# A change to a kernel

A Trainium2 kernel in raw Bass. Each change is traced through the code before it is run; then its result is given, and at the end why.

## The inputs

From the reference program:

~~~python
kernel_name = 'mk_xattn_ffn_d1_seqx_r4_f7578e'
_drawn_inputs = setup_inputs
def setup_inputs(seed: int=0):
    np.random.seed(seed)
    _w = jnp.asarray
    def _rec_inputs():
        import jax
        import jax.numpy as jnp
        _rk = jax.random.key(seed)
        x = 7.22e-05 + 1 * jax.random.normal(jax.random.fold_in(_rk, 1), (4, 512, 512), jnp.float32)
        _lenS = 512 - jax.random.randint(jax.random.fold_in(_rk, 7), (4,), 0, max(1, 512 // 4) + 1, jnp.int32)
        _lenS2 = 512 - jax.random.randint(jax.random.fold_in(_rk, 8), (4,), 0, max(1, 512 // 4) + 1, jnp.int32)
        _ctx_2048P = jax.random.normal(jax.random.fold_in(_rk, 11), (4, 16, 512), jnp.float32)
        _ctx_2048c = jax.random.dirichlet(jax.random.fold_in(_rk, 511), 0.3 * jnp.ones((16,), jnp.float32), (4, 512))
        _ctx_2048t = jnp.einsum('bsk,bkd->bsd', _ctx_2048c, _ctx_2048P)
        _ctx_2048t = _ctx_2048t * jax.lax.rsqrt(jnp.mean(jnp.square(_ctx_2048t)) + 1e-12) * 0.953939
        ctx_2048 = 4.13588e-05 + 0.999923 * (_ctx_2048t + 0.3 * jax.random.normal(jax.random.fold_in(_rk, 611), (4, 512, 512), jnp.float32))
        return (x, ctx_2048)
    x, ctx_2048 = _rec_inputs()
    def _L0_xattn_setup():
        import jax, jax.numpy as jnp
        import numpy as np
        N_HEAD = 8
        ALPHA = 5.0
        EPS = 1e-12
        def _l2norm(x, axis):
            n = jnp.sqrt(jnp.sum(x * x, axis=axis, keepdims=True))
            return x / jnp.maximum(n, EPS)
        key = jax.random.key(seed)
        kq, kk, kv = jax.random.split(key, 3)
        B, D, T = (4, 256, 512)
        q = jax.random.normal(kq, (B, D, T), dtype=jnp.float32)
        k = jax.random.normal(kk, (B, D, T), dtype=jnp.float32)
        v = jax.random.normal(kv, (B, D, T), dtype=jnp.float32)
        return {'q': q, 'k': k, 'v': v}
    _L0_xattn_all = _L0_xattn_setup()
    _L0_xattn_in = {k: v for k, v in _L0_xattn_all.items() if k in ()}
    del _L0_xattn_all
    def _L0_ffn_setup():
        import jax, jax.numpy as jnp
        import numpy as np
        B, T, D, E, H = (4, 512, 512, 4, 2048)
        TOPK = 2
        CAPACITY_FACTOR = 1
        key = jax.random.key(seed)
        k0, k1, k2, k3 = jax.random.split(key, 4)
        x = jax.random.normal(k0, (B, T, D), dtype=jnp.float32)
        Wg = jax.random.normal(k1, (D, E), dtype=jnp.float32) * 0.02
        bg = jnp.zeros((E,), dtype=jnp.float32)
        W1 = jax.random.normal(k2, (E, D, H), dtype=jnp.float32) * (1.0 / np.sqrt(D))
        W2 = jax.random.normal(k3, (E, H, D), dtype=jnp.float32) * (1.0 / np.sqrt(H))
        return {'x': x, 'Wg': Wg, 'bg': bg, 'W1': W1, 'W2': W2}
    _L0_ffn_all = _L0_ffn_setup()
    _L0_ffn_in = {k: v for k, v in _L0_ffn_all.items() if k in ('Wg', 'bg', 'W1', 'W2')}
    del _L0_ffn_all
    return {'x': x, 'ctx_2048': ctx_2048, 'L0_ffn_Wg': _L0_ffn_in['Wg'], 'L0_ffn_bg': _L0_ffn_in['bg'], 'L0_ffn_W1': _L0_ffn_in['W1'], 'L0_ffn_W2': _L0_ffn_in['W2']}
def setup_inputs(seed=0):
    import zlib
    import numpy as np
    out = dict(_drawn_inputs(seed))
    spreads = {'L0_ffn_bg': (0.0, 0.1)}
    factors = {}
    for name, (base, spread) in spreads.items():
        noise = np.random.default_rng([zlib.crc32(name.encode()), seed]).standard_normal(out[name].shape)
        drawn = base * np.exp(spread * noise) if base else spread * noise
        out[name] = jnp.asarray(drawn.astype(out[name].dtype))
    for name, factor in factors.items():
        out[name] = (out[name] * factor).astype(out[name].dtype)
    return out
~~~

## The kernel

This version passes the check below. Parts that the changes do not touch are left out, as marked.

~~~python
from contextlib import ExitStack
import concourse.bass as bass
from concourse import mybir
F32 = mybir.dt.float32
F32R = mybir.dt.float32r
BF16 = mybir.dt.bfloat16
U32 = mybir.dt.uint32
ALU = mybir.AluOpType
ACT = mybir.ActivationFunctionType
AX_X = mybir.AxisListType.X
P = 128
B, S, D = 4, 512, 512
HEADS = 8
DH = S // HEADS
ALPHA = 5.0
NORM_EPS2 = 1e-24
LN_EPS = 1e-5
N_TOK = B * S
UNITS = N_TOK // P
TT = D // P
E, H = 4, 2048
CAP = N_TOK // E
ST = CAP // P
KD = D // P
MT = H // P
CHUNK_M = 2
CHUNKS = MT // CHUNK_M
RAW_BUFS, SPLIT_BUFS = 2, 4
AHEAD = 2
XT_AT = 10
FIND_AT = 8
CW = CHUNK_M * P
HALF = KD * CW
KEY_LO, KEY_RANGE, WAYS, ROUNDS = -32.0, 64.0, 32, 6
KEY_MAX, KEY_MIN, KEY_BEND, KEY_SQUEEZE = 16.64, -87.3, 15.0, 8.0
KEY_OUT = -128.0
NO_SLOT = 4096.0
SIGNS = 2 * CAP
QUARTERS = 4
PAY = 5
NO_TOKEN = 2.0 * N_TOK
EARLY = UNITS - 2
C_IDENT, C_BEFORE, C_ONES, C_BLOCK, C_IOTA = (P * n for n in range(5))
C_KVEC = 5 * P
C_PICK = C_KVEC + 1
C_TOK = C_PICK + E
C_TIE = C_TOK + 2 * UNITS
C_SELF = C_TIE + E * E
C_RESET = C_SELF + E * E
C_ALL = C_RESET + E * 2 * UNITS
# ... lines 51 to 68 left out
def xattn_moe_kernel(nc, x, ctx_in, Wg, bg, W1, W2, consts, out):
    x_rows = x.rearrange("b s d -> (b s) d")
    c_rows = ctx_in.rearrange("b s d -> (b s) d")
    out_rows = out.rearrange("b s d -> (b s) d")
    x2n_dram = nc.dram_tensor("x2n_dram", (N_TOK, D), F32, kind="Internal").ap()
    with ExitStack() as stack:
        def sem(name):
            return stack.enter_context(nc.semaphore(name))
        def keep(name, shape, dt=F32):
            return stack.enter_context(nc.sbuf_tensor(name, shape, dt))
        cst = keep("cst", [P, C_ALL])
        wg = keep("wg", [P, KD, E])
        bgb = keep("bgb", [P, E])
        raw = [keep(f"raw{n}", [P, 2 * HALF]) for n in range(RAW_BUFS)]
        w_hi = [keep(f"w_hi{n}", [P, 2 * HALF], F32R) for n in range(AHEAD)]
        w_lo = [keep(f"w_lo{n}", [P, 2 * HALF], F32R) for n in range(AHEAD)]
# ... lines 85 to 137 left out
        with ExitStack() as phase:
            def att(name, shape, dt=F32):
                return phase.enter_context(nc.sbuf_tensor(name, shape, dt))
# ... lines 141 to 147 left out
            q_f = att("q_f", [P, D])
            q_hi = [att(f"q_hi{n}", [P, D], F32R) for n in range(2)]
            q_lo = [att(f"q_lo{n}", [P, D], F32R) for n in range(2)]
            v_t = [att(f"v_t{n}", [P, TT, 4, DH]) for n in range(2)]
            prob = [[att(f"prob{h}{n}", [P, D]) for n in range(TT)] for h in range(2)]
            o_sb = att("o_sb", [P, D])
            p_sum = att("p_sum", [P, D])
            p_inv = att("p_inv", [P, D])
            o_norm = att("o_norm", [P, D])
            x2n = [att(f"x2n{n}", [P, D]) for n in range(2)]
            x2n_t = att("x2n_t", [P, KD, P])
# ... lines 159 to 173 left out
        with ExitStack() as phase:
            def ffn(name, shape, dt=F32):
                return phase.enter_context(nc.sbuf_tensor(name, shape, dt))
# ... lines 177 to 184 left out
        four = stack.enter_context(nc.psum_tensor("four", [P, 4, 512], F32))
        two = [stack.enter_context(nc.psum_tensor(f"two{n}", [P, 512], F32)) for n in range(2)]
        bank_t = stack.enter_context(nc.psum_tensor("bank_t", [P, 512], F32))
        bank_m = stack.enter_context(nc.psum_tensor("bank_m", [P, 512], F32))
        s_ps, o_ps = four, two
# ... lines 190 to 192 left out
        cst_in = sem("cst_in")
        wg_in = sem("wg_in")
        bg_in = sem("bg_in")
        bf_done = sem("bf_done")
        x_in = [sem(f"x_in{n}") for n in range(2)]
        c_in = [sem(f"c_in{n}") for n in range(2)]
        v_ones = sem("v_ones")
        power_set = sem("power_set")
        bn_done = sem("bn_done")
        mv_done = sem("mv_done")
# ... lines 203 to 207 left out
        csq_done = sem("csq_done")
        xsq_done = sem("xsq_done")
# ... lines 210 to 217 left out
        rq_ready = sem("rq_ready")
        q_done = sem("q_done")
        qhi_done = sem("qhi_done")
        q_split = sem("q_split")
        v_ready = sem("v_ready")
        v_taken = sem("v_taken")
        scores_ready = sem("scores_ready")
        exp_done = sem("exp_done")
        pv_done = sem("pv_done")
        sum_taken = sem("sum_taken")
        o_taken = [sem(f"o_taken{h}") for h in range(2)]
        inv_done = sem("inv_done")
        on_done = sem("on_done")
        x2_done = sem("x2_done")
# ... lines 232 to 235 left out
        x2n_done = sem("x2n_done")
# ... lines 237 to 248 left out
        thr_done = sem("thr_done")
# ... lines 250 to 265 left out
        wlo_done = sem("wlo_done")
# ... lines 267 to 278 left out
        def number(u):
            return 2 * u[0] + u[1]
        def after(u):
            return (u[0], 1) if u[1] == 0 else (u[0] + 1, 0)
        def before(u):
            return (u[0], 0) if u[1] == 1 else (u[0] - 1, 1)
        def run_units(engine, unit):
            last = UNITS // 2 - 1
            unit((0, 0), 0, 3)
            unit((0, 1), 1, 3)
            unit((1, 0), 2, 3)
            with engine.Fori(1, last - 1) as h:
                unit((h, 1), 3, 3)
                unit((h + 1, 0), 3, 3)
            unit((last - 1, 1), 3, 2)
            unit((last, 0), 3, 1)
            unit((last, 1), 3, 0)
# ... lines 296 to 303 left out
        def _(sp):
# ... lines 305 to 324 left out
            load_c((0, 1))
            sp.dma_start(bgb[:, :], bg.rearrange("(a e) -> a e", a=1).broadcast_to([P, E])).then_inc(bg_in, 16)
            def store_unit(u):
                n = number(u)
                sp.wait_ge(x2_done, n + 1)
                sp.dma_start(out_rows[bass.ds(n * P, P), :].rearrange("p (a d) -> p a d", a=1),
                             x_all[:, bass.ds(n, 1), :]).then_inc(x2_stored, 16)
                sp.wait_ge(x2n_done, n + 1)
                sp.dma_start(x2n_dram[bass.ds(n * P, P), :], x2n[u[1]][:, :]).then_inc(x2n_stored[u[1]], 16)
            def load_next(u):
                n = number(u)
                sp.wait_ge(xn_done, n - 1)
                load_x(u)
                sp.wait_ge(k_split, n - 1)
                sp.wait_ge(v_ready, n - 1)
                load_c(u)
            load_next((1, 0))
            load_next((1, 1))
            for c in range(RAW_BUFS):
                load_chunk(0, c)
            load_next((2, 0))
            store_unit((0, 0))
            end = UNITS // 2 - 1
            with sp.Fori(2, end) as h:
                load_next((h, 1))
                store_unit((h - 2, 1))
                load_next((h + 1, 0))
                store_unit((h - 1, 0))
            load_next((end, 1))
            for u in ((end - 2, 1), (end - 1, 0), (end - 1, 1), (end, 0), (end, 1)):
                store_unit(u)
            def expert(e, last):
                for c in range(CHUNKS):
                    k = c + RAW_BUFS
                    if last and k >= CHUNKS:
                        break
                    sp.wait_ge(wlo_done, e * CHUNKS + c + 1)
                    load_chunk(e if k < CHUNKS else e + 1, k % CHUNKS)
            run_experts(sp, expert)
            sp.wait_ge(x2_stored, 16 * UNITS)
            for n in range(2):
                sp.wait_ge(x2n_stored[n], 16 * UNITS // 2)
            sp.wait_ge(scattered, 16 * ST * E)
        @block.gpsimd
        def _(pool):
            def inv_sqrt(dst, src, n):
                return nc.gpsimd.tensor_tensor(dst, src, power[:, 0:n], ALU.pow)
            nc.gpsimd.memset(power[:, :], -0.5).then_inc(power_set, 1)
            for n in range(2):
                nc.gpsimd.memset(v_t[n][:, :, 1:3, :], 1.0).then_inc(v_ones, 1)
            pool.wait_ge(power_set, 1)
            def prepare(u):
                pool.wait_ge(var_done, number(u) + 1)
                inv_sqrt(rstd[:, :], var_e[:, :], 1).then_inc(rstd_done, 1)
            def query_norms(u):
                pool.wait_ge(ssq_floor, number(u) + 1)
                inv_sqrt(rnorm[u[1]][:, 1, :, :].rearrange("p t h -> p (t h)"), ss_max[:, 8:16], 8
                         ).then_inc(rq_done, 1)
            def key_norms(u):
                pool.wait_ge(ssk_floor, number(u) + 1)
                inv_sqrt(rnorm[u[1]][:, 0, :, :].rearrange("p t h -> p (t h)"), ss_max[:, 0:8], 8
                         ).then_inc(rk_done, 1)
            def key_remainders(u):
                n = number(u)
                pool.wait_ge(khi_done, n + 1)
                nc.gpsimd.tensor_tensor(k_lo[u[1]][:, :], c_sb[u[1]][:, :], k_hi[u[1]][:, :].bitcast(F32),
                                        ALU.subtract).then_inc(k_split, 1)
                pool.wait_ge(k_split, n + 1)
            def finish(u):
                n = number(u)
                pool.wait_ge(var2_done, n + 1)
                inv_sqrt(rstd2[:, :], var2_e[:, :], 1).then_inc(rstd2_done, 1)
            prepare((0, 0))
            prepare((0, 1))
            nc.gpsimd.memset(x_got[:, :, :], 0.0).then_inc(got_clear, 1)
            query_norms((0, 0))
            key_remainders((0, 0))
            key_norms((0, 0))
            key_remainders((0, 1))
            query_norms((0, 1))
            prepare((1, 0))
            nc.gpsimd.memset(o_got[:, :, :], 0.0).then_inc(got_clear, 1)
            def first_low(c):
                pool.wait_ge(whi_done, c + 1)
                nc.gpsimd.tensor_tensor(w_lo[c][:, :], raw[c][:, :], w_hi[c][:, :].bitcast(F32), ALU.subtract
                                        ).then_inc(wlo_done, 1)
            def unit(u, behind, ahead):
                if not ahead:
                    pool.wait_ge(x2n_done, number(u) - 1)
                    for c in range(AHEAD):
                        first_low(c)
                if ahead:
                    if behind:
                        pool.wait_ge(exp_done, TT * number(u))
                    key_norms(after(u))
                if ahead > 1:
                    key_remainders(after(after(u)))
                    query_norms(after(after(u)))
                if behind:
                    finish(before(u))
                if ahead > 2:
                    prepare(after(after(after(u))))
            run_units(pool, unit)
            finish((UNITS // 2 - 1, 1))
            pool.wait_ge(logit_done, UNITS)
            pool.wait_ge(x2_stored, 16 * UNITS)
            for n in range(2):
                pool.wait_ge(x2n_stored[n], 16 * UNITS // 2)
            pool.wait_ge(got_clear, 2)
            def gather_x(e):
                pool.wait_ge(idx_done, e + 1)
                for t in range(ST):
                    nc.gpsimd.indirect_dma_start(
# ... lines 438 to 458 left out
        def _(act):
            def square_queries(u, reused):
                n = number(u)
                act.wait_ge(xt_done, n + 1)
                if reused:
                    act.wait_ge(ssq_done, n)
                nc.scalar.activation(x_sq[:, :], bank_m[:, :], ACT.Square).then_inc(xsq_done, 1)
            def take_v(u, behind):
                n = number(u)
                act.wait_ge(v_ready, n + 1)
                if behind > 1:
                    act.wait_ge(pv_done, TT * (n - 1))
                nc.scalar.activation(v_t[u[1]][:, :, 0:4:3, :],
                                     bank_t[:, :].rearrange("p (t h d) -> p t h d", t=TT, h=2),
                                     ACT.Copy).then_inc(v_taken, 1)
                if behind:
                    act.wait_ge(ssk_done, n)
                nc.scalar.activation(c_sq[:, :], bank_t[:, :], ACT.Square).then_inc(csq_done, 1)
            def round_keys(u, reused):
                n = number(u)
                act.wait_ge(c_in[u[1]], 16 * (u[0] + 1))
                if reused:
                    act.wait_ge(scores_ready, TT * (n - 1))
                nc.scalar.activation(k_hi[u[1]][:, :], c_sb[u[1]][:, :], ACT.Copy).then_inc(khi_done, 1)
            def exponentials(u, t, reused):
                g = TT * number(u) + t
                act.wait_ge(scores_ready, g + 1)
                if reused:
                    act.wait_ge(pv_done, g - TT + 1)
                for h in range(2):
                    last = nc.scalar.activation(prob[h][t][:, :], s_ps[:, 2 * (t % 2) + h, :], ACT.Exp,
                                                scale=rnorm[u[1]][:, 0, t, h:h + 1])
                last.then_inc(exp_done, 1)
            def take_o(u, reused):
                n = number(u)
                act.wait_ge(pv_done, TT * (n + 1))
                if reused:
                    act.wait_ge(on_done, n)
                nc.scalar.activation(p_sum[0:DH, :], o_ps[0][DH:P, :], ACT.Copy)
                nc.scalar.activation(o_sb[0:DH, :], o_ps[0][0:DH, :], ACT.Copy).then_inc(o_taken[0], 1)
                nc.scalar.activation(p_sum[DH:P, :], o_ps[1][0:DH, :], ACT.Copy).then_inc(sum_taken, 1)
                nc.scalar.activation(o_sb[DH:P, :], o_ps[1][DH:P, :], ACT.Copy).then_inc(o_taken[1], 1)
            def take_x2t(u):
                act.wait_ge(x2t_ready, number(u) + 1)
                nc.scalar.activation(x2n_t[:, :, :], bank_t[:, :].rearrange("p (k t) -> p k t", k=KD),
                                     ACT.Copy).then_inc(x2t_taken, 1)
            def split_hi(e, c):
                act.wait_ge(raw_in[c % RAW_BUFS], 32 * ((CHUNKS // RAW_BUFS) * e + c // RAW_BUFS + 1))
                nc.scalar.activation(w_hi[c % SPLIT_BUFS][:, :], raw[c % RAW_BUFS][:, :], ACT.Copy
                                     ).then_inc(whi_done, 1)
            round_keys((0, 0), False)
            act.wait_ge(v_ones, 2)
            square_queries((0, 0), False)
            take_v((0, 0), 0)
            square_queries((0, 1), True)
            round_keys((0, 1), False)
            act.wait_ge(rk_done, 1)
            exponentials((0, 0), 0, False)
            exponentials((0, 0), 1, False)
            def unit(u, behind, ahead):
                exponentials(u, 2, behind > 0)
                if ahead:
                    take_v(after(u), behind + 1)
                exponentials(u, 3, behind > 0)
                if behind > 1:
                    take_x2t(before(before(u)))
                if ahead > 1:
                    square_queries(after(after(u)), True)
                    round_keys(after(after(u)), True)
                if ahead:
                    act.wait_ge(rk_done, number(u) + 2)
                    exponentials(after(u), 0, True)
                    exponentials(after(u), 1, True)
                if ahead in (1, 2):
                    split_hi(0, 2 - ahead)
                take_o(u, behind > 0)
            run_units(act, unit)
            take_x2t((UNITS // 2 - 1, 0))
            act.wait_ge(key_set, 1)
            nc.scalar.activation(key_w[:, 0:EARLY, :, :], key[:, 0:EARLY, :].unsqueeze(3)
                                 .broadcast_to([P, EARLY, E, WAYS]), ACT.Copy).then_inc(key_done, 1)
            def count_signs(r):
                act.wait_ge(thr_done, r + 1)
                nc.scalar.activation(junk_a[:, :], four_flat[:, 0:SIGNS], ACT.Sign, scale=-1.0, bias=thr[:, 0:1],
                                     accum_out=excess[:, :]).then_inc(signs_done, 1)
# ... lines 544 to 555 left out
            def expert(e, last):
                for m in range(MT):
                    n = MT * e + m
                    act.wait_ge(z_ready, n + 1)
                    nc.scalar.activation(h_f[m % 2][:, :], z_ps[m % 2][:, :], ACT.Gelu)
                    nc.scalar.activation(h_hi[m % 2][:, :], z_ps[m % 2][:, :], ACT.Gelu).then_inc(gelu_done, 1)
                    if m % CHUNK_M == 0:
                        c = m // CHUNK_M + AHEAD
                        if c < CHUNKS:
                            split_hi(e, c)
                        elif not last:
                            split_hi(e + 1, c - CHUNKS)
            run_experts(act, expert)
        @block.vector
        def _(dve):
            def statistics(u):
                n = number(u)
                dve.wait_ge(x_in[u[1]], 16 * (u[0] + 1))
                nc.vector.bn_stats(stats[:, :], x_all[:, bass.ds(n, 1), :].rearrange("p a d -> p (a d)")
                                   ).then_inc(bn_done, 1)
                dve.wait_ge(bn_done, n + 1)
                nc.vector.memset(pad[:, :], 0.0)
                nc.vector.bn_aggr(mv[:, :], stats[:, :]).then_inc(mv_done, 1)
                dve.wait_ge(mv_done, n + 1)
                nc.vector.tensor_scalar(var_e[:, :], mv[:, 1:2], LN_EPS, None, ALU.add).then_inc(var_done, 1)
# ... lines 581 to 601 left out
            def take_logits(u):
                n = number(u)
                dve.wait_ge(logit_ready, n + 1)
                nc.vector.tensor_tensor(logits[:, bass.ds(n, 1), :].rearrange("p a e -> p (a e)"),
                                        bank_t[:, 0:E], bgb[:, :], ALU.add).then_inc(logit_done, 1)
# ... lines 607 to 619 left out
            def widen_queries(u):
                dve.wait_ge(rq_done, number(u) + 1)
                nc.vector.tensor_copy(wide_q[:, :, :, :], rnorm[u[1]][:, 1, :, :].unsqueeze(3)
                                      .broadcast_to([P, TT, 2, DH])).then_inc(wq_done, 1)
            def invert_sums(u):
                n = number(u)
                dve.wait_ge(sum_taken, n + 1)
                nc.vector.reciprocal(p_inv[:, :], p_sum[:, :]).then_inc(inv_done, 1)
            def residual(u):
                n = number(u)
                xu = x_all[:, bass.ds(n, 1), :].rearrange("p a d -> p (a d)")
                dve.wait_ge(o_taken[1], n + 1)
                dve.wait_ge(inv_done, n + 1)
                nc.vector.tensor_tensor(o_norm[:, :], o_sb[:, :], p_inv[:, :], ALU.mult).then_inc(on_done, 1)
                dve.wait_ge(on_done, n + 1)
                nc.vector.tensor_tensor(xu, xu, o_norm[:, :], ALU.add).then_inc(x2_done, 1)
            def statistics_x2(u):
                n = number(u)
                xu = x_all[:, bass.ds(n, 1), :].rearrange("p a d -> p (a d)")
                dve.wait_ge(x2_done, n + 1)
                nc.vector.memset(pad[:, :], 0.0)
                nc.vector.bn_stats(stats2[:, :], xu).then_inc(bn2_done, 1)
                dve.wait_ge(bn2_done, n + 1)
                nc.vector.memset(pad2[:, :], 0.0)
                nc.vector.bn_aggr(mv2[:, :], stats2[:, :]).then_inc(mv2_done, 1)
                dve.wait_ge(mv2_done, n + 1)
                nc.vector.tensor_scalar(var2_e[:, :], mv2[:, 1:2], LN_EPS, None, ALU.add).then_inc(var2_done, 1)
            def normalize_x2(u, reused):
                n = number(u)
                xu = x_all[:, bass.ds(n, 1), :].rearrange("p a d -> p (a d)")
                dve.wait_ge(rstd2_done, n + 1)
                if reused:
                    dve.wait_ge(x2n_stored[u[1]], 16 * u[0])
                nc.vector.tensor_scalar(x2n[u[1]][:, :], xu, mv2[:, 0:1], rstd2[:, 0:1], ALU.subtract, ALU.mult
                                        ).then_inc(x2n_done, 1)
# ... lines 655 to 665 left out
            nc.vector.tensor_copy(ones_b[:, :], cst[:, C_ONES:C_ONES + P]).then_inc(bf_done, 1)
            nc.vector.tensor_copy(block_b[:, :], cst[:, C_BLOCK:C_BLOCK + P]).then_inc(bf_done, 1)
            for n in range(2):
                nc.vector.tensor_copy(parts[:, :, :, n], cst[:, C_TOK + n * UNITS:C_TOK + (n + 1) * UNITS]
                                      .unsqueeze(1).broadcast_to([P, E, UNITS])).then_inc(bf_done, 1)
            sum_query_squares((0, 1))
            statistics((1, 0))
            widen_queries((0, 1))
            def unit(u, behind, ahead):
                if ahead:
                    queries(after(u), after(after(u)) if ahead > 1 else None)
                    sum_key_squares(after(u))
                if behind:
                    invert_sums(before(u))
                if ahead > 1:
                    sum_query_squares(after(after(u)))
                if behind:
                    residual(before(u))
                    statistics_x2(before(u))
                if ahead > 2:
                    statistics(after(after(after(u))))
                if behind:
                    normalize_x2(before(u), behind > 2)
                if ahead > 1:
                    widen_queries(after(after(u)))
                if behind > 1:
                    take_logits(before(before(u)))
            run_units(dve, unit)
            end = (UNITS // 2 - 1, 1)
            done = [0]
# ... lines 696 to 744 left out
            nc.vector.tensor_scalar(thr[:, :], cst[:, C_KVEC:C_KVEC + 1], width, KEY_LO, ALU.mult, ALU.add
                                    ).then_inc(thr_done, 1)
            invert_sums(end)
            take_logits(before(end))
            residual(end)
            statistics_x2(end)
            normalize_x2(end, True)
            early = EARLY * P
            dve.wait_ge(key_t, 1)
            dve.wait_ge(thr_done, 1)
            link(nc.vector.tensor_scalar(junk[:, 0:early - SIGNS], four_flat[:, SIGNS:early], thr[:, 0:1], None,
                                         ALU.is_ge, ALU.add, accum_out=count0[:, :]))
# ... lines 757 to 764 left out
            def part(n):
                return parts[:, :, :, n].rearrange("p e t -> p t e")
# ... lines 767 to 902 left out
            for e in range(1, E):
                payload(e)
            dve.wait_ge(prob_done, 1)
            nc.vector.memset(credit[:, :], 0.0).then_inc(y_done, ST)
            def expert(e, last):
                for m in range(MT):
                    dve.wait_ge(gelu_done, MT * e + m + 1)
                    nc.vector.tensor_tensor(h_lo[m % 2][:, :], h_f[m % 2][:, :], h_hi[m % 2][:, :].bitcast(F32),
                                            ALU.subtract).then_inc(h_split, 1)
                    if m % CHUNK_M == 0:
                        c = m // CHUNK_M + AHEAD
# ... lines 914 to 933 left out
        def _(pe):
            def transpose_queries(u):
                pe.wait_ge(xn_done, number(u) + 1)
                for t in range(TT):
                    last = nc.tensor.transpose(bank_m[:, t * P:(t + 1) * P], x_norm[:, t * P:(t + 1) * P], ident)
                last.then_inc(xt_done, 1)
            def values(u):
                pe.wait_ge(c_in[u[1]], 16 * (u[0] + 1))
                for t in range(TT):
                    last = nc.tensor.transpose(bank_t[:, t * P:(t + 1) * P], c_sb[u[1]][:, t * P:(t + 1) * P],
                                               ident)
                last.then_inc(v_ready, 1)
            def spread_queries(u):
                pe.wait_ge(wq_done, number(u) + 1)
                for t in range(TT):
                    last = nc.tensor.transpose(bank_m[:, t * P:(t + 1) * P],
                                               wide_q[:, t, :, :].rearrange("p h d -> p (h d)"), ident)
                last.then_inc(rq_ready, 1)
            def scores(u, t, reused):
                if reused:
                    pe.wait_ge(exp_done, TT * number(u) + t - 1)
                keys = slice(t * P, (t + 1) * P)
                terms = ((k_hi, q_hi), (k_hi, q_lo), (k_lo, q_hi))
                for n, (k_part, q_part) in enumerate(terms):
                    for h in range(2):
                        ch = slice(DH * h, DH * (h + 1))
                        last = nc.tensor.matmul(s_ps[:, 2 * (t % 2) + h, :], k_part[u[1]][ch, keys],
                                                q_part[u[1]][ch, :], start=(n == 0), stop=(n == len(terms) - 1))
                last.then_inc(scores_ready, 1)
            def weighted_values(u, t, reused=False):
                pe.wait_ge(exp_done, TT * number(u) + t + 1)
                for h in range(2):
                    if reused:
                        pe.wait_ge(o_taken[h], number(u))
                    last = nc.tensor.matmul(o_ps[h][:, :], v_t[u[1]][:, t, 2 * h:2 * h + 2, :]
                                            .rearrange("p a d -> p (a d)"), prob[h][t][:, :],
                                            start=(t == 0), stop=(t == TT - 1))
                last.then_inc(pv_done, 1)
            def transpose_x2(u):
                pe.wait_ge(x2n_done, number(u) + 1)
                for k in range(KD):
                    last = nc.tensor.transpose(bank_t[:, k * P:(k + 1) * P], x2n[u[1]][:, k * P:(k + 1) * P],
                                               ident)
                last.then_inc(x2t_ready, 1)
            def router_logits(u):
                pe.wait_ge(x2t_taken, number(u) + 1)
                for k in range(KD):
                    last = nc.tensor.matmul(bank_t[:, 0:E], x2n_t[:, k, :], wg[:, k, :],
                                            start=(k == 0), stop=(k == KD - 1))
                last.then_inc(logit_ready, 1)
            pe.wait_ge(ident_in, 16)
            transpose_queries((0, 0))
            values((0, 0))
            spread_queries((0, 0))
            pe.wait_ge(qhi_done, 1)
            transpose_queries((0, 1))
            pe.wait_ge(q_split, 1)
# ... lines 991 to 993 left out
            def unit(u, behind, ahead):
                n = number(u)
                if behind == 2:
                    pe.wait_ge(wg_in, 16)
                    pe.wait_ge(bf_done, 5)
                scores(u, 2, True)
                scores(u, 3, True)
                if ahead:
                    if behind > 2:
                        pe.wait_ge(logit_done, n - 2)
                    else:
                        pe.wait_ge(csq_done, n + 1)
                    values(after(u))
                    spread_queries(after(u))
                pe.wait_ge(v_taken, n + 1)
                weighted_values(u, 0, behind > 0)
                weighted_values(u, 1)
                if behind > 1:
                    if ahead:
                        pe.wait_ge(csq_done, n + 2)
                    else:
                        pe.wait_ge(logit_done, n - 2)
                    transpose_x2(before(before(u)))
                if ahead > 1:
                    pe.wait_ge(qhi_done, n + 2)
                    transpose_queries(after(after(u)))
                if ahead:
                    pe.wait_ge(q_split, n + 2)
                    pe.wait_ge(k_split, n + 2)
                    scores(after(u), 0, True)
                    scores(after(u), 1, True)
                if behind > 1:
                    router_logits(before(before(u)))
                weighted_values(u, 2)
                weighted_values(u, 3)
            run_units(pe, unit)
            end = (UNITS // 2 - 1, 1)
            def transpose_keys(a, b, part):
                pe.wait_ge(key_done, part)
                for t in range(a, b):
                    last = nc.tensor.transpose(four[:, t // 4, (t % 4) * P:(t % 4 + 1) * P],
# ... lines 1035 to 1131 left out
_INS = ["x", "ctx_2048", "L0_ffn_Wg", "L0_ffn_bg", "L0_ffn_W1", "L0_ffn_W2"]
def kernel(**inputs):
# ... lines 1134 to 1138 left out
    for name, a in [(n, np.ascontiguousarray(inputs[n])) for n in _INS] + [("consts", constants())]:
        arrays[f"in_{name}"] = a
        args.append(nc.dram_tensor(f"in_{name}", a.shape, F32, kind="ExternalInput").ap())
    out = nc.dram_tensor("out_0", (B, S, D), F32, kind="ExternalOutput").ap()
# ... lines 1143 to 1146 left out
~~~

## The check

Each version is built for the chip and then run in the instruction-level simulator with its race detector on. The run must end, and the outputs must be finite and agree with the reference within bounds. A version can fail by a data race, a semaphore race, a deadlock, NaN or inf, wrong values, a read of memory that it has not written, or a refusal by the build. The simulator fills memory that was never written with NaN and refuses most reads of bytes that still belong to an earlier tile.

## Change 1, to the kernel above

~~~diff
--- before.py
+++ after.py
@@ -27,6 +27,8 @@
 CHUNKS = MT // CHUNK_M
 RAW_BUFS, SPLIT_BUFS = 2, 4
 AHEAD = 2
+FEW = 2 * D // P
+DVE_HEADS, POOL_HEADS = (1,), (0,)
 XT_AT = 10
 FIND_AT = 8
 CW = CHUNK_M * P
@@ -71,6 +73,7 @@
     c_rows = ctx_in.rearrange("b s d -> (b s) d")
     out_rows = out.rearrange("b s d -> (b s) d")
     x2n_dram = nc.dram_tensor("x2n_dram", (N_TOK, D), F32, kind="Internal").ap()
+    inv_dram = nc.dram_tensor("inv_dram", (2 * D,), F32, kind="Internal").ap()
     with ExitStack() as stack:
         def sem(name):
             return stack.enter_context(nc.semaphore(name))
@@ -148,10 +151,13 @@
             q_f = att("q_f", [P, D])
             q_hi = [att(f"q_hi{n}", [P, D], F32R) for n in range(2)]
             q_lo = [att(f"q_lo{n}", [P, D], F32R) for n in range(2)]
-            v_t = [att(f"v_t{n}", [P, TT, 4, DH]) for n in range(2)]
+            v_t = [att(f"v_t{n}", [P, TT, 2, DH]) for n in range(2)]
             prob = [[att(f"prob{h}{n}", [P, D]) for n in range(TT)] for h in range(2)]
             o_sb = att("o_sb", [P, D])
             p_sum = att("p_sum", [P, D])
+            half_sum = [[att(f"half_sum{h}{n}", [P, D]) for n in range(2)] for h in range(2)]
+            few = att("few", [P, FEW])
+            few_inv = att("few_inv", [P, FEW])
             p_inv = att("p_inv", [P, D])
             o_norm = att("o_norm", [P, D])
             x2n = [att(f"x2n{n}", [P, D]) for n in range(2)]
@@ -196,7 +202,6 @@
         bf_done = sem("bf_done")
         x_in = [sem(f"x_in{n}") for n in range(2)]
         c_in = [sem(f"c_in{n}") for n in range(2)]
-        v_ones = sem("v_ones")
         power_set = sem("power_set")
         bn_done = sem("bn_done")
         mv_done = sem("mv_done")
@@ -224,8 +229,14 @@
         scores_ready = sem("scores_ready")
         exp_done = sem("exp_done")
         pv_done = sem("pv_done")
+        halves_done = [sem(f"halves_done{h}") for h in range(2)]
+        sums_ready = sem("sums_ready")
         sum_taken = sem("sum_taken")
-        o_taken = [sem(f"o_taken{h}") for h in range(2)]
+        few_in = sem("few_in")
+        few_done = sem("few_done")
+        few_out = sem("few_out")
+        inv_in = sem("inv_in")
+        o_taken = sem("o_taken")
         inv_done = sem("inv_done")
         on_done = sem("on_done")
         x2_done = sem("x2_done")
@@ -331,6 +342,21 @@
                              x_all[:, bass.ds(n, 1), :]).then_inc(x2_stored, 16)
                 sp.wait_ge(x2n_done, n + 1)
                 sp.dma_start(x2n_dram[bass.ds(n * P, P), :], x2n[u[1]][:, :]).then_inc(x2n_stored[u[1]], 16)
+            def spread_inverse(u):
+                n = number(u)
+                sp.wait_ge(sum_taken, n + 1)
+                for h in range(2):
+                    half = slice(h * P // 2, (h + 1) * P // 2)
+                    sp.dma_start(few[half, :].rearrange("(a q) j -> a q j", a=1),
+                                 p_sum[DH * h:DH * h + 1, :].rearrange("a (q j) -> a q j", j=FEW)
+                                 ).then_inc(few_in, 16)
+                sp.wait_ge(few_done, n + 1)
+                sp.dma_start(inv_dram.rearrange("(p j) -> p j", j=FEW), few_inv[:, :]).then_inc(few_out, 16)
+                sp.wait_ge(few_out, 16 * (n + 1))
+                for h in range(2):
+                    sp.dma_start(p_inv[DH * h:DH * (h + 1), :],
+                                 inv_dram[D * h:D * (h + 1)].rearrange("(a d) -> a d", a=1).broadcast_to([DH, D])
+                                 ).then_inc(inv_in, 16)
             def load_next(u):
                 n = number(u)
                 sp.wait_ge(xn_done, n - 1)
@@ -343,15 +369,20 @@
             for c in range(RAW_BUFS):
                 load_chunk(0, c)
             load_next((2, 0))
+            spread_inverse((0, 0))
             store_unit((0, 0))
             end = UNITS // 2 - 1
             with sp.Fori(2, end) as h:
                 load_next((h, 1))
+                spread_inverse((h - 2, 1))
                 store_unit((h - 2, 1))
                 load_next((h + 1, 0))
+                spread_inverse((h - 1, 0))
                 store_unit((h - 1, 0))
             load_next((end, 1))
             for u in ((end - 2, 1), (end - 1, 0), (end - 1, 1), (end, 0), (end, 1)):
+                if number(u) < EARLY:
+                    spread_inverse(u)
                 store_unit(u)
             def expert(e, last):
                 for c in range(CHUNKS):
@@ -370,8 +401,6 @@
             def inv_sqrt(dst, src, n):
                 return nc.gpsimd.tensor_tensor(dst, src, power[:, 0:n], ALU.pow)
             nc.gpsimd.memset(power[:, :], -0.5).then_inc(power_set, 1)
-            for n in range(2):
-                nc.gpsimd.memset(v_t[n][:, :, 1:3, :], 1.0).then_inc(v_ones, 1)
             pool.wait_ge(power_set, 1)
             def prepare(u):
                 pool.wait_ge(var_done, number(u) + 1)
@@ -390,6 +419,12 @@
                 nc.gpsimd.tensor_tensor(k_lo[u[1]][:, :], c_sb[u[1]][:, :], k_hi[u[1]][:, :].bitcast(F32),
                                         ALU.subtract).then_inc(k_split, 1)
                 pool.wait_ge(k_split, n + 1)
+            def half_sums(u, n, h, reused):
+                pool.wait_ge(exp_done, TT * number(u) + 2 * n + 2)
+                if reused:
+                    pool.wait_ge(sums_ready, number(u))
+                nc.gpsimd.tensor_tensor(half_sum[h][n][:, :], prob[h][2 * n][:, :], prob[h][2 * n + 1][:, :],
+                                        ALU.add).then_inc(halves_done[h], 1)
             def finish(u):
                 n = number(u)
                 pool.wait_ge(var2_done, n + 1)
@@ -404,28 +439,45 @@
             query_norms((0, 1))
             prepare((1, 0))
             nc.gpsimd.memset(o_got[:, :, :], 0.0).then_inc(got_clear, 1)
-            def first_low(c):
+            def first_low(c, q):
                 pool.wait_ge(whi_done, c + 1)
-                nc.gpsimd.tensor_tensor(w_lo[c][:, :], raw[c][:, :], w_hi[c][:, :].bitcast(F32), ALU.subtract
-                                        ).then_inc(wlo_done, 1)
+                part = slice(q * HALF // 2, (q + 1) * HALF // 2)
+                low_part = nc.gpsimd.tensor_tensor(w_lo[c][:, part], raw[c][:, part], w_hi[c][:, part].bitcast(F32),
+                                                   ALU.subtract)
+                if q == 3:
+                    low_part.then_inc(wlo_done, 1)
             def unit(u, behind, ahead):
-                if not ahead:
-                    pool.wait_ge(x2n_done, number(u) - 1)
-                    for c in range(AHEAD):
-                        first_low(c)
+                n = number(u)
+                for h in POOL_HEADS:
+                    if ahead:
+                        pool.wait_ge(rq_ready, n + 2)
+                    half_sums(u, 0, h, behind > 0)
                 if ahead:
                     if behind:
-                        pool.wait_ge(exp_done, TT * number(u))
+                        pool.wait_ge(exp_done, TT * n)
                     key_norms(after(u))
+                for h in POOL_HEADS:
+                    if ahead > 1:
+                        pool.wait_ge(xsq_done, n + 3)
+                    half_sums(u, 1, h, behind > 0)
                 if ahead > 1:
+                    query_norms(after(after(u)))
+                if ahead > 2:
+                    prepare(after(after(after(u))))
+                if ahead > 1:
+                    if behind:
+                        pool.wait_ge(x2_done, n)
                     key_remainders(after(after(u)))
-                    query_norms(after(after(u)))
                 if behind:
                     finish(before(u))
-                if ahead > 2:
-                    prepare(after(after(after(u))))
             run_units(pool, unit)
+            pool.wait_ge(sums_ready, UNITS)
+            for q in range(3):
+                first_low(0, q)
             finish((UNITS // 2 - 1, 1))
+            for q in range(3, 8):
+                pool.wait_ge(thr_done, q - 1)
+                first_low(q // 4, q % 4)
             pool.wait_ge(logit_done, UNITS)
             pool.wait_ge(x2_stored, 16 * UNITS)
             for n in range(2):
@@ -463,17 +515,19 @@
                 if reused:
                     act.wait_ge(ssq_done, n)
                 nc.scalar.activation(x_sq[:, :], bank_m[:, :], ACT.Square).then_inc(xsq_done, 1)
-            def take_v(u, behind):
+            def square_keys(u, behind):
                 n = number(u)
                 act.wait_ge(v_ready, n + 1)
-                if behind > 1:
-                    act.wait_ge(pv_done, TT * (n - 1))
-                nc.scalar.activation(v_t[u[1]][:, :, 0:4:3, :],
-                                     bank_t[:, :].rearrange("p (t h d) -> p t h d", t=TT, h=2),
-                                     ACT.Copy).then_inc(v_taken, 1)
                 if behind:
                     act.wait_ge(ssk_done, n)
                 nc.scalar.activation(c_sq[:, :], bank_t[:, :], ACT.Square).then_inc(csq_done, 1)
+            def take_v(u, behind):
+                n = number(u)
+                if behind > 1:
+                    act.wait_ge(pv_done, TT * (n - 1))
+                nc.scalar.activation(v_t[u[1]][:, :, :, :],
+                                     bank_t[:, :].rearrange("p (t h d) -> p t h d", t=TT, h=2),
+                                     ACT.Copy).then_inc(v_taken, 1)
             def round_keys(u, reused):
                 n = number(u)
                 act.wait_ge(c_in[u[1]], 16 * (u[0] + 1))
@@ -485,6 +539,8 @@
                 act.wait_ge(scores_ready, g + 1)
                 if reused:
                     act.wait_ge(pv_done, g - TT + 1)
+                    for h in range(2):
+                        act.wait_ge(halves_done[h], 2 * (number(u) - 1) + t // 2 + 1)
                 for h in range(2):
                     last = nc.scalar.activation(prob[h][t][:, :], s_ps[:, 2 * (t % 2) + h, :], ACT.Exp,
                                                 scale=rnorm[u[1]][:, 0, t, h:h + 1])
@@ -494,10 +550,13 @@
                 act.wait_ge(pv_done, TT * (n + 1))
                 if reused:
                     act.wait_ge(on_done, n)
-                nc.scalar.activation(p_sum[0:DH, :], o_ps[0][DH:P, :], ACT.Copy)
-                nc.scalar.activation(o_sb[0:DH, :], o_ps[0][0:DH, :], ACT.Copy).then_inc(o_taken[0], 1)
-                nc.scalar.activation(p_sum[DH:P, :], o_ps[1][0:DH, :], ACT.Copy).then_inc(sum_taken, 1)
-                nc.scalar.activation(o_sb[DH:P, :], o_ps[1][DH:P, :], ACT.Copy).then_inc(o_taken[1], 1)
+                nc.scalar.activation(o_sb[:, :], o_ps[0][:, :], ACT.Copy).then_inc(o_taken, 1)
+            def take_sums(u, reused):
+                n = number(u)
+                act.wait_ge(sums_ready, n + 1)
+                if reused:
+                    act.wait_ge(few_in, 32 * n)
+                nc.scalar.activation(p_sum[:, :], o_ps[1][:, :], ACT.Copy).then_inc(sum_taken, 1)
             def take_x2t(u):
                 act.wait_ge(x2t_ready, number(u) + 1)
                 nc.scalar.activation(x2n_t[:, :, :], bank_t[:, :].rearrange("p (k t) -> p k t", k=KD),
@@ -507,8 +566,8 @@
                 nc.scalar.activation(w_hi[c % SPLIT_BUFS][:, :], raw[c % RAW_BUFS][:, :], ACT.Copy
                                      ).then_inc(whi_done, 1)
             round_keys((0, 0), False)
-            act.wait_ge(v_ones, 2)
             square_queries((0, 0), False)
+            square_keys((0, 0), 0)
             take_v((0, 0), 0)
             square_queries((0, 1), True)
             round_keys((0, 1), False)
@@ -516,21 +575,26 @@
             exponentials((0, 0), 0, False)
             exponentials((0, 0), 1, False)
             def unit(u, behind, ahead):
+                if behind and ahead:
+                    take_sums(before(u), behind > 1)
+                if ahead:
+                    square_keys(after(u), behind + 1)
+                    take_v(after(u), behind + 1)
                 exponentials(u, 2, behind > 0)
-                if ahead:
-                    take_v(after(u), behind + 1)
                 exponentials(u, 3, behind > 0)
+                if ahead > 1:
+                    square_queries(after(after(u)), True)
                 if behind > 1:
                     take_x2t(before(before(u)))
-                if ahead > 1:
-                    square_queries(after(after(u)), True)
-                    round_keys(after(after(u)), True)
                 if ahead:
                     act.wait_ge(rk_done, number(u) + 2)
                     exponentials(after(u), 0, True)
                     exponentials(after(u), 1, True)
-                if ahead in (1, 2):
-                    split_hi(0, 2 - ahead)
+                if ahead > 1:
+                    round_keys(after(after(u)), True)
+                if not ahead:
+                    for c in range(AHEAD):
+                        split_hi(0, c)
                 take_o(u, behind > 0)
             run_units(act, unit)
             take_x2t((UNITS // 2 - 1, 0))
@@ -621,15 +685,27 @@
                 dve.wait_ge(rq_done, number(u) + 1)
                 nc.vector.tensor_copy(wide_q[:, :, :, :], rnorm[u[1]][:, 1, :, :].unsqueeze(3)
                                       .broadcast_to([P, TT, 2, DH])).then_inc(wq_done, 1)
+            def invert_few(u):
+                n = number(u)
+                dve.wait_ge(few_in, 32 * (n + 1))
+                nc.vector.reciprocal(few_inv[:, :], few[:, :]).then_inc(few_done, 1)
             def invert_sums(u):
-                n = number(u)
-                dve.wait_ge(sum_taken, n + 1)
-                nc.vector.reciprocal(p_inv[:, :], p_sum[:, :]).then_inc(inv_done, 1)
-            def residual(u):
+                dve.wait_ge(sums_ready, number(u) + 1)
+                nc.vector.reciprocal(p_inv[:, :], o_ps[1][:, :]).then_inc(inv_done, 1)
+            def half_sums(u, n, h, reused):
+                dve.wait_ge(exp_done, TT * number(u) + 2 * n + 2)
+                if reused:
+                    dve.wait_ge(sums_ready, number(u))
+                nc.vector.tensor_tensor(half_sum[h][n][:, :], prob[h][2 * n][:, :], prob[h][2 * n + 1][:, :],
+                                        ALU.add).then_inc(halves_done[h], 1)
+            def residual(u, late=0):
                 n = number(u)
                 xu = x_all[:, bass.ds(n, 1), :].rearrange("p a d -> p (a d)")
-                dve.wait_ge(o_taken[1], n + 1)
-                dve.wait_ge(inv_done, n + 1)
+                dve.wait_ge(o_taken, n + 1)
+                if late:
+                    dve.wait_ge(inv_done, late)
+                else:
+                    dve.wait_ge(inv_in, 32 * (n + 1))
                 nc.vector.tensor_tensor(o_norm[:, :], o_sb[:, :], p_inv[:, :], ALU.mult).then_inc(on_done, 1)
                 dve.wait_ge(on_done, n + 1)
                 nc.vector.tensor_tensor(xu, xu, o_norm[:, :], ALU.add).then_inc(x2_done, 1)
@@ -672,24 +748,32 @@
             statistics((1, 0))
             widen_queries((0, 1))
             def unit(u, behind, ahead):
+                if behind > 1:
+                    normalize_x2(before(before(u)), behind > 2)
+                if not ahead:
+                    invert_sums(before(u))
                 if ahead:
                     queries(after(u), after(after(u)) if ahead > 1 else None)
                     sum_key_squares(after(u))
-                if behind:
-                    invert_sums(before(u))
+                for h in DVE_HEADS:
+                    half_sums(u, 0, h, behind > 0)
+                if behind and ahead:
+                    invert_few(before(u))
                 if ahead > 1:
                     sum_query_squares(after(after(u)))
-                if behind:
-                    residual(before(u))
-                    statistics_x2(before(u))
+                for h in DVE_HEADS:
+                    half_sums(u, 1, h, behind > 0)
                 if ahead > 2:
                     statistics(after(after(after(u))))
-                if behind:
-                    normalize_x2(before(u), behind > 2)
+                if behind > 1:
+                    take_logits(before(before(u)))
                 if ahead > 1:
                     widen_queries(after(after(u)))
-                if behind > 1:
-                    take_logits(before(before(u)))
+                if behind:
+                    residual(before(u), 0 if ahead else 1)
+                    statistics_x2(before(u))
+                if not ahead:
+                    normalize_x2(before(u), True)
             run_units(dve, unit)
             end = (UNITS // 2 - 1, 1)
             done = [0]
@@ -746,7 +830,7 @@
                                     ).then_inc(thr_done, 1)
             invert_sums(end)
             take_logits(before(end))
-            residual(end)
+            residual(end, 2)
             statistics_x2(end)
             normalize_x2(end, True)
             early = EARLY * P
@@ -962,13 +1046,24 @@
                 last.then_inc(scores_ready, 1)
             def weighted_values(u, t, reused=False):
                 pe.wait_ge(exp_done, TT * number(u) + t + 1)
+                if reused:
+                    pe.wait_ge(o_taken, number(u))
                 for h in range(2):
-                    if reused:
-                        pe.wait_ge(o_taken[h], number(u))
-                    last = nc.tensor.matmul(o_ps[h][:, :], v_t[u[1]][:, t, 2 * h:2 * h + 2, :]
-                                            .rearrange("p a d -> p (a d)"), prob[h][t][:, :],
+                    last = nc.tensor.matmul(o_ps[0][DH * h:DH * (h + 1), :], v_t[u[1]][:, t, h, :], prob[h][t][:, :],
                                             start=(t == 0), stop=(t == TT - 1))
                 last.then_inc(pv_done, 1)
+            def sums(u, behind, ahead):
+                for h in range(2):
+                    pe.wait_ge(halves_done[h], 2 * (number(u) + 1))
+                if not ahead:
+                    pe.wait_ge(inv_done, 1)
+                elif behind:
+                    pe.wait_ge(sum_taken, number(u))
+                for n in range(2):
+                    for h in range(2):
+                        last = nc.tensor.matmul(o_ps[1][DH * h:DH * (h + 1), :], cst[:, C_ONES:C_ONES + DH],
+                                                half_sum[h][n][:, :], start=(n == 0), stop=(n == 1))
+                last.then_inc(sums_ready, 1)
             def transpose_x2(u):
                 pe.wait_ge(x2n_done, number(u) + 1)
                 for k in range(KD):
@@ -982,6 +1077,7 @@
                                             start=(k == 0), stop=(k == KD - 1))
                 last.then_inc(logit_ready, 1)
             pe.wait_ge(ident_in, 16)
+            pe.wait_ge(cst_in, 16)
             transpose_queries((0, 0))
             values((0, 0))
             spread_queries((0, 0))
@@ -996,27 +1092,27 @@
                 if behind == 2:
                     pe.wait_ge(wg_in, 16)
                     pe.wait_ge(bf_done, 5)
-                scores(u, 2, True)
-                scores(u, 3, True)
                 if ahead:
                     if behind > 2:
                         pe.wait_ge(logit_done, n - 2)
                     else:
-                        pe.wait_ge(csq_done, n + 1)
+                        pe.wait_ge(v_taken, n + 1)
                     values(after(u))
                     spread_queries(after(u))
+                scores(u, 2, True)
+                scores(u, 3, True)
                 pe.wait_ge(v_taken, n + 1)
                 weighted_values(u, 0, behind > 0)
                 weighted_values(u, 1)
+                if ahead > 1:
+                    pe.wait_ge(qhi_done, n + 2)
+                    transpose_queries(after(after(u)))
                 if behind > 1:
                     if ahead:
-                        pe.wait_ge(csq_done, n + 2)
+                        pe.wait_ge(v_taken, n + 2)
                     else:
                         pe.wait_ge(logit_done, n - 2)
                     transpose_x2(before(before(u)))
-                if ahead > 1:
-                    pe.wait_ge(qhi_done, n + 2)
-                    transpose_queries(after(after(u)))
                 if ahead:
                     pe.wait_ge(q_split, n + 2)
                     pe.wait_ge(k_split, n + 2)
@@ -1026,6 +1122,7 @@
                     router_logits(before(before(u)))
                 weighted_values(u, 2)
                 weighted_values(u, 3)
+                sums(u, behind, ahead)
             run_units(pe, unit)
             end = (UNITS // 2 - 1, 1)
             def transpose_keys(a, b, part):
~~~

### Trace

1. The hunks, in the diff's order.
- Constants: `FEW = 8`, head 1 goes to DVE and head 0 to Pool.
- New DRAM buffer `inv_dram` (1024 floats).
- `v_t` shrinks to [P,4,2,64]. New SBUF buffers `half_sum` (4 × 2 KiB), `few`, `few_inv`.
- Semaphores: `v_ones` goes, `o_taken` becomes single, and `halves_done[2]`, `sums_ready`, `few_in/done/out`, `inv_in` are new.
- SP: `spread_inverse` for units 0..13.
- Pool: ones memset removed, `half_sums` added, `key_remainders` and `finish` moved, first low parts cut in quarters.
- ACT: `square_keys` and `take_v` separated, `take_sums` added, `round_keys` and `split_hi` moved.
- DVE: `invert_few`, `half_sums`, later `normalize_x2`.
- PE: 64-column products into halves of `o_ps[0]`, `sums` into `o_ps[1]`, a `cst_in` wait, `values` ahead of `scores`.

2. Constants and allocation. The net growth is 8192 + 64 − 4096 = 4160 bytes per partition, and only in the attention phase. The total cannot be formed. The offsets of `o_sb` and `p_inv` move against the second phase's buffers. Whether an early write there meets a late read of `p_inv` depends on allocations that are left out, so this stays a small open risk.

3. Meaning of the new products. `o_ps[0][DH*h:DH*(h+1), :]` takes lhsT `v_t[...][:, t, h, :]` of [128,64] and a moving operand of [128,512]: one bank, partitions 0..63 and 64..127. Does the second head's `start` at t=0 clear the first head's bits? The Trainium skill's PSUM page says the clearing covers the bank times the quadrants written. Head 0 writes quadrants 0 and 1, head 1 quadrants 2 and 3, so the groups are independent. The `sums` groups split the same way. The stationary operand there is `cst[:, C_ONES:C_ONES + DH]`; `cst_in` is waited first. Each of 64 rows receives the full sum over 512 keys.

4. Old layout against new. Formerly head 0 sat in rows 0..63 of bank 0 and head 1 in rows 64..127 of bank 1. Now `o_sb[:, :]` takes both from `o_ps[0]`, at the same places. `v_t` is written fully by `take_v` (2 heads × 64), so removing the ones memset leaves nothing unwritten.

5. Indices of the spread. For h=0, `few[0:64]` receives row 0 of `p_sum` as 64 × 8; for h=1, `few[64:128]` receives row 64. `inv_dram` index p·8+j puts head h at 512h, and the broadcast returns it to 64 partitions. The destination view is `(a q) j -> a q j` with a=1, so the partition step sits after a leading dim. Is this the mis-addressing in the skill's DMA rules, where partitions come from dim 0 only? Here the leading dim has size 1. The same page chooses engines by the slowest non-size-1 dim, but does not say whether a size-1 leading dim is dropped for addressing. The doubt remains; the shape is at least equal on both sides.

6. Races in the spread chain, unit n.
- `p_sum`: ACT waits `few_in >= 32*n`, meaning both DMAs of every earlier unit landed.
- `few`: the next DMA follows `sp.wait_ge(few_done, n + 1)`.
- `few_inv`: `invert_few(n+1)` waits `few_in` 32(n+2), which SP issues only after `few_out` 16(n+1).
- `inv_dram` and `p_inv`: SP's next write follows `few_done` n+2, which DVE raises after `residual(n)` waited `inv_in` 32(n+1) and `on_done`.

Two DMAs share a semaphore, but every wait is for the full 32 and the next pair is gated, so no partial count can pass.

7. Tail counts. ACT and DVE handle sums of units 0..13 (`behind and ahead`, u=1..14). SP does 0, then 1..10 in the loop (h=2..6), then 11, 12, 13 because `EARLY` is 14. Unit 14: DVE unit 15 runs `invert_sums`, giving `inv_done` 1; PE `sums(15)` waits that before overwriting `o_ps[1]`. Unit 15 waits for `inv_done` 2. PE `sums(14)` waits `sum_taken` 14, given by ACT in unit 14. All agree.

8. Can SP lock the loop? The order is load k, spread k−4, store k−4. Spread n−1 stands behind load n+3 and store n−2. Load n+3 needs `v_ready` n+2, from `values(n+1)` at the head of PE unit n; that needs `logit_done` n−2, from DVE unit n−1. It needs `k_split` n+2 from Pool unit n−1, which waits `x2_done` n−1, from `residual(n-2)`; spread n−2 is already issued. Store n−2 needs `normalize_x2(n-2)`, now first in DVE unit n, ahead of `invert_few(n-1)`. With n=1: load 4 needs `v_ready` 3, from PE unit 1 after `v_taken` 2. No cycle.

9. Pool's waits. `half_sums(u,0)` waits `rq_ready` n+2, from the head of PE unit n, fed by `widen_queries(n+1)` of DVE unit n−1. `half_sums(u,1)` waits `xsq_done` n+3: ACT does it after `exponentials(u,3)`, once PE transposes after `weighted_values(u,1)`. None of these needs a later Pool instruction. `finish(n-2)` in Pool unit n−1 feeds `normalize_x2` in DVE unit n. `key_remainders` overwrites `k_lo` of unit n−1 only after `khi_done`, itself after `scores_ready` 4n.

10. Reuse of `prob` and `half_sum`. `exponentials(n+1,0)` waits `halves_done[h]` 2n+1 and `pv_done` 4n+1. `exponentials(n,2)` waits 2n, both pairs of unit n−1. `half_sums` waits `sums_ready` n before overwriting. Each `halves_done[h]` has one incrementing engine. Closed.

11. `bank_t`. In unit n≥3 `values` waits `logit_done` n−2, so logits of n−3 have been read. `transpose_x2` waits `v_taken` n+2; `take_v` follows `square_keys` on ACT's FIFO, so both reads are finished. ACT's order (`square_queries`, `take_x2t`, next exponentials) matches PE's new order, so no crossed wait.

12. Late `normalize_x2`. In unit n it overwrites the `x2n` of n−4, whose logits DVE took in unit n−2; the store is waited (`16 * u[0]`). `mv2` is rewritten only by the following statistics, and `rstd2` only by Pool's `finish`, which waits for their `var2_done`. In unit 15, 13 and then 14 are normalized; 14 overwrites unit 12's tile, already read, after `x2n_stored[0]` 112.

13. Low parts: quarters of 512 cover 2048 columns. `wlo_done` rises once per chunk on q=3; per Q7 core order makes earlier parts finished by then. The `thr_done` waits are 2..6; ACT's printed wait `r + 1` with six rounds reaches 6, and `finish` of unit 15 comes before them. The rounds themselves are left out.

14. Weighing. No certain fault stands. The riskiest new access is the `inv_dram`/`p_inv` round trip, closed by `inv_in` 32(n+1) ahead of the next `few_done`. Open points are the size-1 leading dim in the `few` DMA, the shifted phase offsets, and the unseen reuse of `two[1]` after DVE's last read. The forecast is that the version passes.

Verdict before the run: it passes the check (chance of passing: 77 in 100).

### Result

The version was refused by the build.

~~~text
AssertionError: Cannot rearrange SBTensorHandle or PSumTensorHandle across different partitions
  line 1240, in kernel: xattn_moe_kernel(nc, *args, out)
  line 314, in xattn_moe_kernel: @block.sync
  line 372, in _: spread_inverse((0, 0))
  line 350, in spread_inverse: sp.dma_start(few[half, :].rearrange("(a q) j -> a q j", a=1),
~~~

## Trying a fix

The message refuses a `rearrange` of an on-chip handle across partitions, and its innermost frame is line 350, the first DMA of `spread_inverse`. There `few[half, :]` is 64 partitions by 8 columns, and `"(a q) j -> a q j"` with `a=1` splits the partition axis. Step 5 saw that leading dimension but doubted only its addressing. The change added the view to match `p_sum`, one partition whose 512 columns are seen as 1 × 64 × 8. The `p_sum` view splits only columns. A repair must spread columns over partitions without reshaping an SBUF partition axis. DRAM has no such axis: each row can go to a buffer as [1, 512] and return as [64, 8]. `inv_dram` cannot serve, since nothing orders its next sums after the broadcast reads. No other printed view splits an SBUF partition axis.

~~~diff
--- before.py
+++ after.py
@@ -75,4 +75,5 @@
     x2n_dram = nc.dram_tensor("x2n_dram", (N_TOK, D), F32, kind="Internal").ap()
     inv_dram = nc.dram_tensor("inv_dram", (2 * D,), F32, kind="Internal").ap()
+    sum_dram = nc.dram_tensor("sum_dram", (2 * D,), F32, kind="Internal").ap()
     with ExitStack() as stack:
         def sem(name):
@@ -233,4 +234,5 @@
         sums_ready = sem("sums_ready")
         sum_taken = sem("sum_taken")
+        sum_out = sem("sum_out")
         few_in = sem("few_in")
         few_done = sem("few_done")
@@ -347,7 +349,10 @@
                 sp.wait_ge(sum_taken, n + 1)
                 for h in range(2):
+                    sp.dma_start(sum_dram[D * h:D * (h + 1)].rearrange("(a d) -> a d", a=1),
+                                 p_sum[DH * h:DH * h + 1, :]).then_inc(sum_out, 16)
+                sp.wait_ge(sum_out, 32 * (n + 1))
+                for h in range(2):
                     half = slice(h * P // 2, (h + 1) * P // 2)
-                    sp.dma_start(few[half, :].rearrange("(a q) j -> a q j", a=1),
-                                 p_sum[DH * h:DH * h + 1, :].rearrange("a (q j) -> a q j", j=FEW)
+                    sp.dma_start(few[half, :], sum_dram[D * h:D * (h + 1)].rearrange("(q j) -> q j", j=FEW)
                                  ).then_inc(few_in, 16)
                 sp.wait_ge(few_done, n + 1)
~~~

Both DMAs now have equal shapes and reshape only DRAM. `sum_out` gains 32 per unit and is waited in full. `few_in` keeps its 32, so the waits of ACT and DVE stand, and `few_done` orders the next write of `sum_dram` after both reads. One semaphore and 4 KiB of DRAM are added, no SBUF. The refusal may have hidden a fault in the shifted attention offsets or the unseen later phase; that is the main risk. Chance of passing: 70 in 100.

The patched version failed with a semaphore race.

~~~text
SemaphoreRace: DVE (I-2208) increments semaphore 185:wlo_done from 2 to 3 and is not ordered after SP (I-4455)'s wait for it >= 2, which can be met by Pool (I-646) (incremented it to 2) and also by this update: on hardware the wait may pass after either.
~~~

### A second try, on top of the first

The first fault is gone: the build succeeds, and a second fault that it hid shows. SP's wait for `wlo_done` at 2 counts Pool's two `first_low` increments, raised at `q == 3` of each chunk. DVE's increment to 3 follows chunk 0's first Gelu; neither SP's wait nor Pool's increment to 2 is ordered before it. Formerly Pool ran both low parts ahead of `finish`, whose `rstd2_done` DVE awaits in `normalize_x2`. The change moved quarters 3 to 7 behind the last `finish`, cutting that order. Step 13 named the move and counted the increments without ordering DVE's. A repair must put DVE's increment after Pool's second. A DVE wait for `wlo_done` at 2 before its experts does so and keeps the quarters; restoring the old place would undo them.

~~~diff
--- before.py
+++ after.py
@@ -994,4 +994,5 @@
             dve.wait_ge(prob_done, 1)
             nc.vector.memset(credit[:, :], 0.0).then_inc(y_done, ST)
+            dve.wait_ge(wlo_done, AHEAD)
             def expert(e, last):
                 for m in range(MT):
~~~

With the wait, every DVE increment of `wlo_done` follows the two that SP's wait counts, and Pool's own two are in order, so lower waits are safe too. Pool's quarters need `thr_done` up to 6, likely all raised before the experts, so no lock is expected. No buffer or semaphore is added. What remains is a further fault in the expert phase or in the output values. Chance of passing: 82 in 100.

The patched version passed the check.

The pass confirms the patch cures both faults for the check; it was not run on a chip. It gives up the direct SBUF copy for a DRAM trip. "`inv_dram` cannot serve" is false: `store_unit` waits `x2_done`, hence `inv_in`, before the next spread. "must put DVE's increment after Pool's second" is too strong: separate semaphores for Pool's and DVE's low parts, with the waits adapted, could also serve. Placing that increment after a Gelu, and every DVE increment behind the new wait, rests on left-out lines.

## Why change 1 failed

The deciding rule for the refusal is in the message; a factor of 1 does not exempt the pattern. The printed views of the earlier kernel never split an SBUF partition axis: `bg.rearrange("(a e) -> a e", a=1)` splits a DRAM tensor.

For the second fault, where every increment of the semaphore is 1, an increment that a wait did not count is safe only when ordered after that wait or after the increments it counted.

On a chip. The build refuses this version, so no program exists and nothing reaches a chip.

The trace in hindsight. Step 5 went wrong. It quoted the right view, "destination view is `(a q) j -> a q j` with a=1", and asked whether it would mis-address at run time. It never asked whether the builder accepts the view at all. It then closed on "the shape is at least equal on both sides", which says nothing about the legality of a partition split.

The printed code gave a hint. SBUF views such as `"p a d -> p (a d)"`, `"p t h -> p (t h)"` and the PSUM view `"p (k t) -> p k t"` keep the partition letter alone. The Trainium skill's SBUF page adds that an operand's partitions come from dim 0 alone, which made the new form suspect. Step 14 listed the view as an open point but ranked the `inv_dram`/`p_inv` round trip above it. Its "No certain fault stands" was false: the build refuses the view of step 5, and the order lost in step 13 was a second fault.

Step 13 followed the moved low parts on Pool but did not ask what orders DVE's later increments of `wlo_done` behind Pool's two. The second run showed that DVE's increment to 3 was ordered neither after SP's wait nor after Pool's second; the patched version makes DVE wait for `wlo_done` at 2 before its experts.

To carry over. When a change adds a `rearrange` of an SBUF or PSUM tensor, in a DMA or in a compute operand, check that the pattern leaves the partition axis as one untouched letter; this build refused a split of it even with a factor of 1, while the same split on DRAM is accepted. When it moves an increment of a semaphore that two engines raise, check again what orders the other engine's increments.
